# A change to a kernel

A Trainium2 kernel in raw Bass. Each change is traced through the code before it is run; then its result is given, and at the end why.

## The inputs

From the reference program:

~~~python
kernel_name = 'mk_sandwich_d1_jaxref_r8_f4ca7e'
~~~

The reference program's inputs, by name, type and shape:

~~~text
L0_attn_x: float32 [8, 512, 128]
L0_attn_w_q: float32 [16, 64, 128]
L0_attn_w_k: float32 [16, 64, 128]
L0_attn_w_v: float32 [16, 64, 128]
L0_attn_w_o: float32 [1024, 128]
L0_ffn_wqkv: float32 [2, 128, 1536]
L0_ffn_q_scale: float32 [2, 64]
L0_ffn_k_scale: float32 [2, 64]
L0_ffn_wo: float32 [2, 512, 128]
L0_ffn_ln_g: float32 [2, 128]
L0_ffn_ln_b: float32 [2, 128]
L0_ffn_w1: float32 [2, 128, 682]
L0_ffn_b1: float32 [2, 682]
L0_ffn_w2: float32 [2, 341, 128]
L0_ffn_b2: float32 [2, 128]
~~~

## The kernel

This version passes the check below. Parts that the changes do not touch are left out, as marked.

~~~python
from contextlib import ExitStack
import numpy as np
import concourse.bass as bass
from concourse import mybir
F32 = mybir.dt.float32
F32R = mybir.dt.float32r
F16 = mybir.dt.float16
BF16 = mybir.dt.bfloat16
ALU = mybir.AluOpType
ACT = mybir.ActivationFunctionType
AX = mybir.AxisListType
P = 128
BATCH, T, C = 8, 512, 128
NT = T // P
H, DK = 16, 64
PAIRS = H // 2
DEPTH = 2
# ... lines 18 to 21 left out
HID = int(C * 4 * 2 / 3)
HC = [(0, 128), (128, 128), (256, HID - 256)]
# ... lines 24 to 37 left out
def turned_end(g):
# ... lines 39 to 43 left out
    if s == 5 and 1 <= b <= BATCH:
        return [("back", b - 1)]
# ... lines 46 to 51 left out
HIGHS = {use: n for n, use in enumerate(u for u in TURNED if u[0] != "back")}
TILES = BATCH * NT
# ... lines 54 to 60 left out
def bank_uses(l):
    five, wides = [], []
    for s in LSLOTS:
# ... lines 64 to 68 left out
        five += [("back", l * BATCH + t // NT) for t in tile_at(s, -2, NT - 1)]
        five += [("ot", l * TILES + t) for t in tile_at(s, -1)]
    return five, wides
FIVES = [use for l in range(DEPTH) for use in bank_uses(l)[0]]
FIVE = {use: n for n, use in enumerate(FIVES)}
FIVE_HIGH = {use: n for n, use in enumerate(u for u in FIVES if u[0] not in ("o", "back"))}
WIDES = [use for l in range(DEPTH) for use in bank_uses(l)[1]]
WIDE = {use: n for n, use in enumerate(WIDES)}
def shifts(t):
    return (t // NT + 1) * (2 if t % NT else 1)
CSLOTS = range(-4, BATCH + 6)
CHUNKS = len(HC)
def batch_at(s, k):
# ... lines 82 to 87 stand in the diff
def sandwich(nc, x, w_q, w_k, w_v, w_o, wqkv, q_scale, k_scale, wo, ln_g, ln_b, w1, b1, w2, b2,
             ident_c, causal_c, band_c, rope_cos_c, rope_sin_c, out):
    ctx = ExitStack()
    with ctx:
        def sb(name, shape, dt=F32):
# ... lines 93 to 97 left out
        xf = sb("xf", [P, 2 * BATCH * NT, C])
        x1 = xf[:, BATCH * NT:, :]
# ... lines 100 to 107 left out
        b2c = sb("b2c", [P, DEPTH])
        bigs = sb("big", [P, 2, 4096], F32R)
        big = [bigs[:, n, :] for n in range(2)]
        mh = [big[0][:, H * C * n:H * C * (n + 1)].rearrange("p (h c) -> p h c", h=H) for n in range(2)]
# ... lines 112 to 118 left out
        xh = sb("xh", [P, NT, C])
# ... lines 120 to 125 left out
        with ExitStack() as first_stage:
# ... lines 127 to 136 left out
            xn = sa("xn", [P, NT, C])
            bk = sa("bk", [P, NT, C])
# ... lines 139 to 142 left out
        wol = [sb(f"wol_{s}", [P, LPAIRS, C], F32R) for s in ("hi", "lo")]
        w1l = [sb(f"w1_{s}", [P, 2 * HID], F32R) for s in ("hi", "lo")]
        w2l = [sb(f"w2_{s}", [P, 3, C], F32R) for s in ("hi", "lo")]
# ... lines 146 to 159 left out
        hs = sb("hs", [P, 3, NT, C])
# ... lines 161 to 177 left out
        s_lw = sem("layer_weights_loaded")
# ... lines 179 to 189 left out
        e_step, e_rstd, e_norm = sem("e_step"), sem("e_rstd"), sem("e_norm")
        b_x_hi, b_x_lo = sem("b_x_hi"), sem("b_x_lo")
        five_ps, five_hi, five_done = sem("five_ps"), sem("five_hi"), sem("five_done")
# ... lines 193 to 203 left out
        c_rows, c_copied = [sem(f"c_rows{n}") for n in range(3)], sem("c_copied")
        c_step, c_root, c_normed = sem("c_step"), sem("c_root"), sem("c_normed")
# ... lines 206 to 223 left out
        raw_q = stage[0:DK, 0:H * C].rearrange("d (h c) -> d h c", h=H)
        raw_k = stage[0:DK, H * C:2 * H * C].rearrange("d (h c) -> d h c", h=H)
# ... lines 226 to 231 left out
        raw_w2 = stage[:, 2816:2816 + 3 * C].rearrange("p (g c) -> p g c", g=3)
        @block.sync
        def _(sp):
# ... lines 235 to 246 left out
            def load(l, part):
                def layer(w, pattern="o a b -> (o a) b", **kw):
                    return w[bass.ds(l, 1)].rearrange(pattern, **kw)
                def column(v, n):
                    sp.dma_start(cols_raw[:, n:n + 1], layer(v, "o (c k) -> (o c) k", k=1)).then_inc(s_lw, 16)
                if part == 0:
                    sp.dma_start(raw_qkv, layer(wqkv)).then_inc(s_lw, 16)
                    sp.dma_start(raw_wo, layer(wo, "o (g p) c -> p (o g) c", p=P)).then_inc(s_lw, 16)
                elif part == 1:
                    sp.dma_start(raw_w1, layer(w1)).then_inc(s_lw, 16)
                    column(ln_g, 0)
                elif part == 2:
                    for n, (r0, rows) in enumerate(HC):
                        sp.dma_start(raw_w2[0:rows, n, :], layer(w2)[r0:r0 + rows, :]).then_inc(s_lw, 16)
# ... lines 261 to 263 left out
                elif part < 7:
                    for n in (2 * (part - 4), 2 * (part - 4) + 1):
                        r0, rows = HC[n % 3]
                        r0 += HID * (n // 3)
                        sp.dma_start(cols_raw[0:rows, 3 + n:4 + n],
                                     layer(b1, "o (c k) -> (o c) k", k=1)[r0:r0 + rows, :]).then_inc(s_lw, 16)
                else:
                    n = part - 7
                    row = (q_scale, k_scale)[n][bass.ds(l, 1), :]
                    sp.dma_start(qks[:, 0, n, :], row.to_broadcast([P, LD])).then_inc(s_lw, 16)
                    sp.dma_start(qks[:, 1, n, 0:LD // 2], row[:, LD // 2:].to_broadcast([P, LD // 2])).then_inc(s_lw, 16)
                    sp.dma_start(qks[:, 1, n, LD // 2:], row[:, 0:LD // 2].to_broadcast([P, LD // 2])).then_inc(s_lw, 16)
# ... lines 276 to 281 left out
            def b_shift_v(l, t):
                g = l * TILES + t
                sp.wait_ge(five_done, FIVE[("v", g)] + 1)
# ... lines 285 to 294 left out
            def local_moves(l):
                for s in LSLOTS:
# ... lines 297 to 302 left out
                    if l + 1 < DEPTH and 0 <= s - LOAD_AT < PARTS:
# ... lines 304 to 306 left out
            def c_place_rows(l, b):
                i, first = l * BATCH + b, slice(NT * b, NT * b + NT)
                sp.wait_ge(five_done, FIVE[("back", i)] + 1)
                if i >= 3:
                    sp.wait_ge(c_normed, NT * (i - 2))
                rows, loaded = hs[:, i % 3, :, :], c_rows[i % 3]
                sp.dma_start(rows[1:P, :, C // 2:], xf[0:P - 1, first, C // 2:]).then_inc(loaded, 16)
                sp.dma_start(rows[0:1, 1:NT, C // 2:], xf[P - 1:P, NT * b:NT * b + NT - 1, C // 2:]).then_inc(loaded, 16)
# ... lines 315 to 322 left out
                if g >= 3:
                    sp.wait_ge(y_ps, g - 2)
                sp.dma_start_transpose(pt[g % 3][:, :, :], parts[g % 2][:, :]).then_inc(p_turned[g % 3], 16)
            for l in range(DEPTH):
# ... lines 327 to 333 stand in the diff
            sp.wait_ge(s_out, 16 * BATCH)
        @block.gpsimd
        def _(pool):
            pool.memset(mhalf[:, :], -0.5).then_inc(pre_pool, 1)
# ... lines 338 to 355 left out
            for g in range(SLOTS):
# ... lines 357 to 366 left out
                if s == 7 and 1 <= b < BATCH:
                    here = slice(NT * (b - 1), NT * b)
                    a_root(e_step, 4 * NT * b - 2 * NT, mv, vare, rstd, e_rstd, 2 * b - 1)
                    a_normed(lambda j: bk[:, j, :], lambda j: xn[:, j, :], mv, rstd, e_norm)
                    pool.wait_ge(e_norm, 9 * b - 5)
                    pool.tensor_tensor(x1[:, here, :], x1[:, here, :], xn[:, :, :], ALU.add).then_inc(e_norm, 1)
                if s == 9 and 1 <= b < BATCH:
                    a_root(e_step, 4 * NT * b, mv, vare, rstd, e_rstd, 2 * b)
                    a_normed(lambda j: x1[:, NT * (b - 1) + j, :], lambda j: xf[:, NT * (b - 1) + j, :],
                             mv, rstd, e_norm)
            def a_last_norm(step):
# ... lines 378 to 380 left out
                elif step in (1, 2):
                    for j in (2 * step - 2, 2 * step - 1):
                        pool.tensor_scalar(xn[:, j, :], bk[:, j, :], mv[:, j, 0:1], rstd[:, j:j + 1],
                                           ALU.subtract, ALU.mult).then_inc(e_norm, 1)
                elif step == 3:
                    here = slice(NT * (b - 1), NT * b)
                    pool.wait_ge(e_norm, 9 * b - 5)
                    pool.tensor_tensor(x1[:, here, :], x1[:, here, :], xn[:, :, :], ALU.add).then_inc(e_norm, 1)
                elif step == 4:
                    a_root(e_step, 4 * NT * b, mv, vare, rstd, e_rstd, 2 * b)
                elif step in (5, 6):
                    for j in (2 * step - 10, 2 * step - 9):
                        n = NT * (b - 1) + j
                        pool.tensor_scalar(xf[:, n, :], x1[:, n, :], mv[:, j, 0:1], rstd[:, j:j + 1],
                                           ALU.subtract, ALU.mult).then_inc(e_norm, 1)
# ... lines 396 to 436 left out
            def c_copy(l, b):
                i = l * BATCH + b
                pool.wait_ge(five_done, FIVE[("back", i)] + 1)
                if i >= 3:
                    pool.wait_ge(c_normed, NT * (i - 2))
                pool.tensor_copy(hs[:, i % 3, :, 0:C // 2], xf[:, NT * b:NT * b + NT, 0:C // 2]).then_inc(c_copied, 1)
# ... lines 443 to 449 left out
            def c_inverse_root(l, b):
                i = l * BATCH + b
                pool.wait_ge(c_step, 2 * NT * (i + 1))
                if i >= 2:
                    pool.wait_ge(c_normed, NT * (i - 1))
                if i:
                    pool.wait_ge(c_root, 4 * i)
                inverse_root(c_root, i, cmv, cvare, cneg, croot[:, i % 2, :], cbias[:, i % 2, :])
            def d_inverse_root(b):
                pool.wait_ge(d_step, 2 * NT * (b + 1))
                if b >= 2:
                    pool.wait_ge(d_normed, NT * (b - 1))
                if b:
                    pool.wait_ge(d_root, 4 * b)
                inverse_root(d_root, b, dmv, dvare, dneg, droot[:, b % 2, :], dbias[:, b % 2, :])
            def c_low(l, b, n):
                i, rows = l * BATCH + b, HC[n][1]
                m = CHUNKS * i + n
# ... lines 468 to 473 stand in the diff
            pool.memset(va[:, :, 1, :, LD:LROW], 0.0).then_inc(pre_pool, 1)
            zero_gaps()
            pool.wait_ge(a_ps, BATCH)
            zero_keys()
            for l in range(DEPTH):
                if l:
                    pool.wait_ge(co_ps, BATCH * l)
# ... lines 481 to 486 stand in the diff
                    for t in tile_at(s, 0):
                        b_low(l, t, 0)
                    for t in tile_at(s, 2):
                        b_refine(l * TILES + t)
                        b_scale(l * TILES + t)
                    for t in tile_at(s, 0):
                        b_low(l, t, 1)
                    for t in tile_at(s, 3):
                        b_add(l * TILES + t)
                    if l == 0 and 2 <= s <= 5:
                        a_last_norm(s - 2)
# ... lines 498 to 525 stand in the diff
                return act.activation(dst, src, ACT.Copy)
            act.wait_ge(s_qk, 48)
            copy(ident16[:, :], ident[:, :]).then_inc(pre_act, 1)
            act.wait_ge(s_const, 32)
            act.wait_ge(s_weights, 32)
# ... lines 531 to 609 left out
            def b_five(use):
                act.wait_ge(five_ps, FIVE[use] + 1)
# ... lines 612 to 623 left out
                else:
                    copy(tail[:, :], bank[5][:, :]).then_inc(five_done, 1)
            def attention_weights(l, n):
                if not l:
                    act.wait_ge(s_lw, 16 * 21)
                    act.wait_ge(y_ps, HEADS_A if n == 3 else HEADS_A - H)
                if l:
                    act.wait_ge(five_ps, FIVE[("v", TILES * l - 1)] + 1)
                    act.wait_ge(wide_ps, WIDE[("qk", TILES * l - 1)] + 1)
                    act.wait_ge(five_ps, FIVE[("o", BATCH * l - 1)] + 1)
                if n < 3:
                    copy(wl[0][:, INNER * n:INNER * n + INNER], raw_qkv[:, INNER * n:INNER * n + INNER]).then_inc(lay_act, 1)
                else:
                    copy(wol[0][:, :, :], raw_wo).then_inc(lay_act, 1)
# ... lines 638 to 644 left out
            def c_norm(l, b):
                i = l * BATCH + b
                act.wait_ge(c_root, 4 * (i + 1))
                if i:
                    act.wait_ge(ct_ps, i)
# ... lines 650 to 655 stand in the diff
                copy(xtb[i % 2][0][:, :], wide[:, T:]).then_inc(ct_hi, 1)
            def c_gelu(l, b, n):
                i, rows = l * BATCH + b, HC[n][1]
                m = CHUNKS * i + n
                act.wait_ge(cg_ps, m + 1)
                act.activation(gel[0:rows, m % 2, :], bank[2 * (m % 2)][0:rows, :], ACT.Gelu,
                               bias=b1f[0:rows, 3 + n:4 + n]).then_inc(c_gel, 1)
            def c_high(l, b, n):
                i, rows = l * BATCH + b, HC[n][1]
                m = CHUNKS * i + n
                act.wait_ge(c_u, m + 1)
                copy(ut[i % 2][0][0:rows, n, :], ugl[0:rows, m % 2, :]).then_inc(cu_hi, 1)
            def c_tail(l, b):
                i = l * BATCH + b
                act.wait_ge(co_ps, i + 1)
                if i:
                    act.wait_ge(co_back, i)
                act.activation(tail[:, :], bank[4][:, :], ACT.Identity, bias=b2c[:, l:l + 1]).then_inc(co_sb, 1)
            def d_norm(b):
                act.wait_ge(d_root, 4 * (b + 1))
                for j in range(NT):
# ... lines 677 to 682 stand in the diff
            a_turned(FIRST[2])
            for g in range(SLOTS):
                if g + 1 < HEADS_A:
                    a_z(g + 1)
                if 1 <= g <= HEADS_A:
# ... lines 688 to 702 left out
                if 0 <= g - WEIGHTS_AT < 3:
                    attention_weights(0, g - WEIGHTS_AT)
                if g == HEADS_A + 1:
                    act.preload_act_table_set("natural_log_exp_and_others")
                    b_five(("x", 0))
                if g == HEADS_A + 5:
                    attention_weights(0, 3)
            for l in range(DEPTH):
# ... lines 711 to 716 stand in the diff
                        b_high(l, t, 0)
                    for t in tile_at(s, 2):
                        b_root(l * TILES + t)
                    for t in tile_at(s, 0):
# ... lines 721 to 732 left out
                        b_keys(l * TILES + t)
                    for t in tile_at(s, 1):
                        b_soft(l, t, 0)
                    for t in tile_at(s, -1, NT - 1):
# ... lines 737 to 783 stand in the diff
            dve.wait_ge(pre_act, 4)
            dve.tensor_tensor(wog[1][:, :, :], raw_o, wog[0][:, :, :].bitcast(F32), ALU.subtract).then_inc(pre_dve, 1)
            for n in range(4):
                dve.wait_ge(pre_act, n + 5)
# ... lines 788 to 813 left out
            def a_turned(use):
                if use[0] == "back":
# ... lines 816 to 878 left out
            def b_normed(l, t, e):
# ... lines 880 to 885 left out
                if g >= 2 and e == 0:
                    dve.wait_ge(five_ps, FIVE[("ot", g - 2)] + 1)
                dve.tensor_tensor(osb[:, g % 2, :].rearrange("p (c e n) -> p c e n", c=LPAIRS, e=2)[:, :, e, :],
                                  y[:, :, 0:LD], linv[:, e, :, None].to_broadcast([P, LPAIRS, LD]), ALU.mult).then_inc(b_norm, 1)
            def b_five(use):
                kind, n = use
                if kind == "back":
                    dve.wait_ge(five_ps, FIVE[use] + 1)
                    here = slice(NT * (n % BATCH), NT * (n % BATCH) + NT)
                    dve.tensor_tensor(xf[:, here, :], bank[5][:, :].rearrange("p (j c) -> p j c", j=NT),
                                      xf[:, here, :], ALU.add).then_inc(five_done, 1)
                    return
                dve.wait_ge(five_hi, FIVE_HIGH[use] + 1)
                if kind == "x":
# ... lines 900 to 902 left out
                    low(t[1][DK:P, 1:T], bank[5][DK:P, 0:T - 1], t[0][DK:P, 1:T]).then_inc(five_done, 1)
                elif kind == "v":
                    v = va[:, n % NT, :, :, 0:LD]
                    low(v[:, 1, :, :], bank[5][:, :].rearrange("p (h n) -> p h n", h=LH), v[:, 0, :, :]).then_inc(five_done, 1)
                else:
                    j = n % NT
                    o = [t[:, :, P * j:P * j + P] for t in ot]
                    low(o[1], bank[5][:, :].rearrange("p (c n) -> p c n", c=LPAIRS), o[0]).then_inc(five_done, 1)
            def attention_table(l, n):
                f, j = divmod(n, NT)
                if not l:
                    dve.wait_ge(s_rope, 32)
                    dve.wait_ge(s_lw, 16 * 21)
                    dve.wait_ge(y_ps, HEADS_A - H)
                if l:
                    dve.wait_ge(b_turned_b, 2 * TILES * l)
                dve.tensor_tensor(ropes[:, f, j, :, :], rope[:, f, j, :, :], qks[:, f, :, :], ALU.mult).then_inc(lay_dve, 1)
            def attention_weights(l, n):
                dve.wait_ge(lay_act, LAYER_COPIES * l + n + 1)
                if n < 3:
                    w = slice(INNER * n, INNER * n + INNER)
                    low(wl[1][:, w], raw_qkv[:, w], wl[0][:, w]).then_inc(lay_dve, 1)
                else:
                    low(wol[1][:, :, :], raw_wo, wol[0][:, :, :]).then_inc(lay_dve, 1)
# ... lines 927 to 946 left out
            def c_stats(l, b):
                i = l * BATCH + b
                dve.wait_ge(c_copied, i + 1)
                dve.wait_ge(c_rows[i % 3], 32 * (i // 3 + 1))
                if i:
                    dve.wait_ge(c_step, 2 * NT * i)
                for j in range(NT):
                    dve.bn_stats(cstats[:, j, :], hs[:, i % 3, j, :]).then_inc(c_step, 1)
                dve.wait_ge(c_step, 2 * NT * i + NT)
                if i:
                    dve.wait_ge(c_root, 4 * i)
                for j in range(NT):
                    dve.bn_aggr(cmv[:, j, :], cstats[:, j, :]).then_inc(c_step, 1)
            def c_xt(l, b):
                i = l * BATCH + b
                dve.wait_ge(ct_hi, i + 1)
                low(xtb[i % 2][1][:, :], wide[:, T:], xtb[i % 2][0][:, :]).then_inc(ct_lo, 1)
            def c_gate(l, b, n):
                i, rows = l * BATCH + b, HC[n][1]
                m = CHUNKS * i + n
                dve.wait_ge(c_gel, m + 1)
                dve.wait_ge(ca_ps, m + 1)
                if m >= 2:
                    dve.wait_ge(cu_lo, m - 1)
                dve.scalar_tensor_tensor(ugl[0:rows, m % 2, :], bank[2 * (m % 2) + 1][0:rows, :], b1f[0:rows, n:n + 1],
                                         gel[0:rows, m % 2, :], ALU.add, ALU.mult).then_inc(c_u, 1)
            def c_add(l, b):
                i, here = l * BATCH + b, slice(NT * b, NT * b + NT)
                dve.wait_ge(co_back, i + 1)
                dve.tensor_tensor(xf[:, here, :], wide[:, 0:T].rearrange("p (j c) -> p j c", j=NT),
                                  xf[:, here, :], ALU.add).then_inc(c_x, 1)
            def d_stats(b):
                dve.wait_ge(c_x, (DEPTH - 1) * BATCH + b + 1)
                if b:
                    dve.wait_ge(d_step, 2 * NT * b)
                for j in range(NT):
                    dve.bn_stats(dstats[:, j, :], xf[:, NT * b + j, :]).then_inc(d_step, 1)
                dve.wait_ge(d_step, 2 * NT * b + NT)
                if b:
                    dve.wait_ge(d_root, 4 * b)
                for j in range(NT):
                    dve.bn_aggr(dmv[:, j, :], dstats[:, j, :]).then_inc(d_step, 1)
            def d_add(b):
# ... lines 990 to 995 stand in the diff
            a_z(0)
            a_turned(FIRST[1])
            a_turned(FIRST[2])
            dve.wait_ge(s_x, 16)
            e_at = 0
            a_z(1)
            for g in range(SLOTS):
# ... lines 1003 to 1012 left out
                if 1 <= b < BATCH:
                    if s == 6:
                        if b >= 2:
                            dve.wait_ge(e_norm, 9 * b - 9)
                        dve.wait_ge(t_done, TURN[("back", b - 1)] + 1)
                        e_at = a_stats(e_step, e_at, lambda j: bk[:, j, :], stats)
                        e_at = a_aggregate(e_step, e_at, stats, mv)
                    if s == 8:
                        dve.wait_ge(e_norm, 9 * b - 4)
# ... lines 1022 to 1033 left out
                if 0 <= g - WEIGHTS_AT < NT:
                    attention_table(0, 2 * (g - WEIGHTS_AT))
                    attention_table(0, 2 * (g - WEIGHTS_AT) + 1)
                if 0 <= g - WEIGHTS_AT - NT < 3:
                    attention_weights(0, g - WEIGHTS_AT - NT)
# ... lines 1039 to 1046 left out
                if g == HEADS_A + 6:
                    attention_weights(0, 3)
            for l in range(DEPTH):
                if l:
                    dve.wait_ge(cu_lo, CHUNKS * BATCH * l)
                    dve.wait_ge(ca_ps, CHUNKS * BATCH * l)
                    for n in range(2):
# ... lines 1054 to 1059 stand in the diff
                        b_sum(l * TILES + t)
                    for t in tile_at(s, 1):
                        b_five(("v", l * TILES + t))
                    for t in tile_at(s, 3):
                        if l or t:
# ... lines 1065 to 1068 left out
                    for t in tile_at(s, -2, NT - 1):
                        b_five(("back", l * BATCH + t // NT))
# ... lines 1071 to 1083 left out
                    if l == 0 and s == 1:
                        dve.wait_ge(e_norm, 9 * BATCH - 9)
                        e_at = a_stats(e_step, e_at, lambda j: bk[:, j, :], stats)
                        e_at = a_aggregate(e_step, e_at, stats, mv)
                    if l == 0 and s == 7:
                        dve.wait_ge(e_norm, 9 * BATCH - 4)
                        e_at = a_stats(e_step, e_at, a_tile(x1, BATCH - 1), stats)
                        e_at = a_aggregate(e_step, e_at, stats, mv)
                    if l == 0 and s == 12:
# ... lines 1093 to 1134 stand in the diff
            for n in range(4):
                for k in range(4):
                    h = 4 * n + k
                    mm = pe.matmul(bank[n][:, P * k:P * k + P], raw_q[:, h, :], raw_k[:, h, :], start=True, stop=True)
                mm.then_inc(pre_pe, 1)
# ... lines 1140 to 1177 left out
            def a_turned(use):
# ... lines 1179 to 1183 left out
                elif use[0] == "back":
# ... lines 1185 to 1192 left out
                else:
                    for j in range(NT):
                        src = {"y": lambda: ysb[:, use[1] % 2, j, :, :].rearrange("p e n -> p (e n)"),
                               "x": lambda: xh[:, j, :],
                               "back": lambda: tail[:, P * j:P * j + P]}[use[0]]()
# ... lines 1198 to 1222 left out
            def five_free(use):
                if FIVE[use]:
                    pe.wait_ge(five_done, FIVE[use])
            def b_qk(l, t):
                g = l * TILES + t
                x = xtb[(g // NT) % 2]
                pe.wait_ge(five_done, FIVE[("x", g // NT)] + 1)
# ... lines 1230 to 1243 left out
            def b_scores(l, t):
# ... lines 1245 to 1256 left out
                for c in range(LPAIRS):
                    for w in range(2):
                        k0 = P * (t % NT) + LD * w
                        for n, m in ((0, 0), (0, 1), (1, 0)):
                            for e in range(2):
                                rows = slice(DK * e, DK * e + DK)
                                last = c == LPAIRS - 1 and w == 1 and n == 1
                                mm = pe.matmul(acc[e][:, P * c:P * c + P], qz[rows, g % 2, n, c, LD * w:LD * w + P],
                                               kz[rows, m, c, k0:k0 + P], start=False, stop=last)
                                if last:
                                    mm.then_inc(b_s, 1)
            def b_pv(l, t, e):
# ... lines 1269 to 1274 left out
                pe.wait_ge(five_done, FIVE[("v", g)] + 1)
# ... lines 1276 to 1286 left out
            def b_five(use):
# ... lines 1288 to 1290 left out
                if kind == "x" and n < BATCH:
                    pe.wait_ge(e_norm, 9 * (n + 1))
                elif kind == "x":
                    pe.wait_ge(c_x, n - BATCH + 1)
                elif kind == "v":
                    pe.wait_ge(lay_dve, LAYER_STEPS * (n // TILES) + ATTENTION_STEPS)
                    pe.wait_ge(five_done, FIVE[("x", n // NT)] + 1)
# ... lines 1298 to 1301 left out
                if kind == "x":
                    for j in range(NT):
                        mm = pe.transpose(bank[5][:, P * j:P * j + P], xf[:, NT * (n % BATCH) + j, :], ident[:, :])
# ... lines 1305 to 1318 left out
            def feed_bias(l):
                pe.wait_ge(s_lw, (l + 1) * 16 * 21)
                if l:
                    pe.wait_ge(co_sb, BATCH * l)
                for n in range(6):
                    r0, rows = HC[n % 3]
                    r0 += HID * (n // 3)
                    mm = pe.matmul(bank[4][0:rows, n:n + 1], raw_w1[:, r0:r0 + rows], cols_raw[:, 1:2], start=True, stop=True)
                mm.then_inc(lay_pe, 1)
            def c_turn(l, b):
                i = l * BATCH + b
                pe.wait_ge(c_normed, NT * (i + 1))
                if b == 0:
                    pe.wait_ge(b_qk_lo, 2 * TILES * (l + 1))
                if i:
                    pe.wait_ge(ct_lo, i)
                for j in range(NT):
                    mm = pe.transpose(wide[:, T + P * j:T + P * j + P], xh[:, j, :], ident[:, :])
                mm.then_inc(ct_ps, 1)
            def c_in(l, b, n):
                i, (r0, rows) = l * BATCH + b, HC[n]
                m = CHUNKS * i + n
                if n == 0:
                    pe.wait_ge(ct_lo, i + 1)
                if b == n == 0:
                    pe.wait_ge(b_exp, 2 * LPAIRS * TILES * (l + 1))
                    pe.wait_ge(lay_dve, LAYER_STEPS * (l + 1))
                if m >= 2:
                    pe.wait_ge(c_u, m - 1)
                for gate, done in ((1, cg_ps), (0, ca_ps)):
                    acc = bank[2 * (m % 2) + 1 - gate][0:rows, :]
                    three(pe, acc, cut(w1l, lambda t: t[:, HID * gate + r0:HID * gate + r0 + rows]),
                          cut(xtb[i % 2], lambda t: t[:, :])).then_inc(done, 1)
            def c_out(l, b):
                i = l * BATCH + b
                if b == 0:
                    pe.wait_ge(b_norm, 2 * TILES * (l + 1))
                if i:
                    pe.wait_ge(co_sb, i)
                for n in range(CHUNKS):
                    rows = HC[n][1]
                    pe.wait_ge(cu_lo, CHUNKS * i + n + 1)
                    mm = three(pe, bank[4][:, :], cut(w2l, lambda t: t[0:rows, n, :]),
                               cut(ut[i % 2], lambda t: t[0:rows, n, :]), start=n == 0, stop=n == CHUNKS - 1)
                mm.then_inc(co_ps, 1)
            def c_back(l, b):
                i = l * BATCH + b
                pe.wait_ge(co_sb, i + 1)
                if i:
                    pe.wait_ge(c_x, i)
# ... lines 1369 to 1374 stand in the diff
            a_turned(FIRST[2])
            a_z(1)
            a_scores(0, 0)
            for g in range(SLOTS):
# ... lines 1379 to 1393 left out
                    a_out((g - 5) // 2)
                for use in turned_end(g):
                    a_turned(use)
                if g == HEADS_A:
# ... lines 1398 to 1403 stand in the diff
                        b_turn(l, t)
                    for t in tile_at(s, -2, NT - 1):
                        b_five(("o", l * BATCH + t // NT))
                    for t in tile_at(s, -1):
# ... lines 1408 to 1417 left out
                            b_five(("x", l * BATCH + t // NT))
                    for t in tile_at(s, -2, NT - 1):
                        b_five(("back", l * BATCH + t // NT))
                    for t in tile_at(s, 1):
                        b_scores(l, t)
# ... lines 1423 to 1451 stand in the diff
    t = np.arange(T, dtype=f)
    freqs = t[:, None] * (f(1.0) / f(10000.0) ** (half / f(LD)))[None, :]
    power = (t - T // 2) / f(WINDOW // 2)
    scale = ((half + f(0.4 * LD)) / f(1.4 * LD))[None, :] ** power[:, None]
# ... lines 1456 to 1469 left out
def kernel(**inputs):
# ... lines 1471 to 1479 left out
    args.append(nc.dram_tensor("out_0", (BATCH, T, C), F32, kind="ExternalOutput").ap())
# ... lines 1481 to 1483 left out
~~~

## The check

Each version is built for the chip and then run in the instruction-level simulator with its race detector on. The run must end, and the outputs must be finite and agree with the reference within bounds. A version can fail by a data race, a semaphore race, a deadlock, NaN or inf, wrong values, a read of memory that it has not written, or a refusal by the build. The simulator fills memory that was never written with NaN and refuses most reads of bytes that still belong to an earlier tile.

## Change 1, to the kernel above

~~~diff
--- before.py
+++ after.py
@@ -82,6 +82,8 @@
     return [s + k] if 0 <= s + k < BATCH else []
 WEIGHTS_AT = HEADS_A - H + 3
 LOAD_AT, PARTS = 4, 9
+FEED_AT = TILES + 1
+AHEAD, AHEAD_AT = 3, 14
 ATTENTION_COPIES, FEED_COPIES = 4, 3
 ATTENTION_STEPS, FEED_STEPS = 2 * NT + 4, 6
 LAYER_COPIES, LAYER_STEPS = ATTENTION_COPIES + FEED_COPIES, ATTENTION_STEPS + FEED_STEPS
@@ -327,7 +329,8 @@
                 local_moves(l)
                 for s in CSLOTS:
                     for b in batch_at(s, 4):
-                        c_place_rows(l, b)
+                        if b >= AHEAD:
+                            c_place_rows(l, b)
                     for b in batch_at(s, -5):
                         if l == DEPTH - 1:
                             d_store(b)
@@ -468,6 +471,29 @@
                 pool.wait_ge(cu_hi, m + 1)
                 pool.tensor_tensor(ut[i % 2][1][0:rows, n, :], ugl[0:rows, m % 2, :],
                                    ut[i % 2][0][0:rows, n, :].bitcast(F32), ALU.subtract).then_inc(cu_lo, 1)
+            def feed_slot(l, s):
+                if l + 1 < DEPTH:
+                    for b in batch_at(s, -1):
+                        c_low(l, b, 2)
+                    for b in batch_at(s, 0):
+                        c_low(l, b, 0)
+                        c_low(l, b, 1)
+                    for b in batch_at(s, 4):
+                        c_copy(l, b)
+                    for b in batch_at(s, 3):
+                        c_inverse_root(l, b)
+                else:
+                    for b in batch_at(s, -1):
+                        c_low(l, b, 1)
+                        c_low(l, b, 2)
+                    for b in batch_at(s, -3):
+                        d_inverse_root(b)
+                    for b in batch_at(s, 4):
+                        c_copy(l, b)
+                    for b in batch_at(s, 3):
+                        c_inverse_root(l, b)
+                    for b in batch_at(s, 0):
+                        c_low(l, b, 0)
             pool.wait_ge(y_ps, HEADS_A)
             pool.memset(vsh[:, :, :, :, :], 0.0).then_inc(pre_pool, 1)
             pool.memset(va[:, :, 0, :, LD:LROW], 1.0).then_inc(pre_pool, 1)
@@ -481,6 +507,8 @@
                     zero_gaps()
                     zero_keys()
                 for s in LSLOTS:
+                    if s >= FEED_AT + CSLOTS[0]:
+                        feed_slot(l, s - FEED_AT)
                     for t in tile_at(s, 2):
                         b_rotate(l * TILES + t)
                         b_clamp(l * TILES + t)
@@ -498,28 +526,8 @@
                     if l == 0 and 8 <= s <= 10:
                         a_last_norm(s - 4)
                 for s in CSLOTS:
-                    if l + 1 < DEPTH:
-                        for b in batch_at(s, -1):
-                            c_low(l, b, 2)
-                        for b in batch_at(s, 0):
-                            c_low(l, b, 0)
-                            c_low(l, b, 1)
-                        for b in batch_at(s, 4):
-                            c_copy(l, b)
-                        for b in batch_at(s, 3):
-                            c_inverse_root(l, b)
-                    else:
-                        for b in batch_at(s, -1):
-                            c_low(l, b, 1)
-                            c_low(l, b, 2)
-                        for b in batch_at(s, -3):
-                            d_inverse_root(b)
-                        for b in batch_at(s, 4):
-                            c_copy(l, b)
-                        for b in batch_at(s, 3):
-                            c_inverse_root(l, b)
-                        for b in batch_at(s, 0):
-                            c_low(l, b, 0)
+                    if s > TILES + 1 - FEED_AT:
+                        feed_slot(l, s)
         @block.scalar
         def _(act):
             def copy(dst, src):
@@ -650,6 +658,16 @@
                 for j in range(NT):
                     act.activation(xh[:, j, :], hs[:, i % 3, j, :], ACT.Identity, bias=cbias[:, i % 2, j:j + 1],
                                    scale=croot[:, i % 2, j:j + 1]).then_inc(c_normed, 1)
+            def c_place_rows(l, b):
+                i, first = l * BATCH + b, slice(NT * b, NT * b + NT)
+                act.wait_ge(five_done, FIVE[("back", i)] + 1)
+                if l:
+                    act.wait_ge(c_normed, NT * (i - 2))
+                else:
+                    act.wait_ge(e_norm, 9 * BATCH)
+                rows, loaded = hs[:, i % 3, :, :], c_rows[i % 3]
+                act.dma_start(rows[0:1, 1:NT, C // 2:], xf[P - 1:P, NT * b:NT * b + NT - 1, C // 2:]).then_inc(loaded, 16)
+                act.dma_start(rows[1:P, :, C // 2:], xf[0:P - 1, first, C // 2:]).then_inc(loaded, 16)
             def c_xt(l, b):
                 i = l * BATCH + b
                 act.wait_ge(ct_ps, i + 1)
@@ -677,6 +695,47 @@
                     t = xf[:, NT * b + j, :]
                     act.activation(t, t, ACT.Identity, bias=dbias[:, b % 2, j:j + 1],
                                    scale=droot[:, b % 2, j:j + 1]).then_inc(d_normed, 1)
+            def feed_slot(l, s):
+                if l + 1 < DEPTH:
+                    for b in batch_at(s, 1):
+                        c_xt(l, b)
+                    for b in batch_at(s, 0):
+                        c_gelu(l, b, 0)
+                    for b in batch_at(s, -1):
+                        c_high(l, b, 2)
+                    for b in batch_at(s, 0):
+                        c_gelu(l, b, 1)
+                        c_high(l, b, 0)
+                    for b in batch_at(s, 2):
+                        c_norm(l, b)
+                    for b in batch_at(s, 0):
+                        c_gelu(l, b, 2)
+                        c_high(l, b, 1)
+                    for b in batch_at(s, -1):
+                        c_tail(l, b)
+                    if s == 0:
+                        act.wait_ge(s_lw, (l + 2) * 16 * 21)
+                    if 1 <= s <= ATTENTION_COPIES:
+                        attention_weights(l + 1, s - 1)
+                else:
+                    for b in batch_at(s, 2):
+                        c_norm(l, b)
+                    for b in batch_at(s, -1):
+                        c_high(l, b, 2)
+                    for b in batch_at(s, 0):
+                        c_gelu(l, b, 0)
+                    for b in batch_at(s, -2):
+                        c_tail(l, b)
+                    for b in batch_at(s, 0):
+                        c_gelu(l, b, 1)
+                    for b in batch_at(s, 1):
+                        c_xt(l, b)
+                    for b in batch_at(s, 0):
+                        c_high(l, b, 0)
+                        c_high(l, b, 1)
+                        c_gelu(l, b, 2)
+                    for b in batch_at(s, -4):
+                        d_norm(b)
             a_turned(FIRST[0])
             a_z(0)
             a_turned(FIRST[1])
@@ -711,6 +770,8 @@
                 if l:
                     act.preload_act_table_set("natural_log_exp_and_others")
                 for s in LSLOTS:
+                    if s >= FEED_AT + CSLOTS[0]:
+                        feed_slot(l, s - FEED_AT)
                     for t in tile_at(s, 1):
                         b_five(("v", l * TILES + t))
                     for t in tile_at(s, 0):
@@ -737,47 +798,11 @@
                         b_five(("o", l * BATCH + t // NT))
                     if s == 0:
                         feed_weights(l)
+                    if s in range(AHEAD_AT, AHEAD_AT + NT * AHEAD, NT):
+                        c_place_rows(l, (s - AHEAD_AT) // NT)
                 for s in CSLOTS:
-                    if l + 1 < DEPTH:
-                        for b in batch_at(s, 1):
-                            c_xt(l, b)
-                        for b in batch_at(s, 0):
-                            c_gelu(l, b, 0)
-                        for b in batch_at(s, -1):
-                            c_high(l, b, 2)
-                        for b in batch_at(s, 0):
-                            c_gelu(l, b, 1)
-                            c_high(l, b, 0)
-                        for b in batch_at(s, 2):
-                            c_norm(l, b)
-                        for b in batch_at(s, 0):
-                            c_gelu(l, b, 2)
-                            c_high(l, b, 1)
-                        for b in batch_at(s, -1):
-                            c_tail(l, b)
-                        if s == 0:
-                            act.wait_ge(s_lw, (l + 2) * 16 * 21)
-                        if 0 <= s < ATTENTION_COPIES:
-                            attention_weights(l + 1, s)
-                    else:
-                        for b in batch_at(s, 2):
-                            c_norm(l, b)
-                        for b in batch_at(s, -1):
-                            c_high(l, b, 2)
-                        for b in batch_at(s, 0):
-                            c_gelu(l, b, 0)
-                        for b in batch_at(s, -2):
-                            c_tail(l, b)
-                        for b in batch_at(s, 0):
-                            c_gelu(l, b, 1)
-                        for b in batch_at(s, 1):
-                            c_xt(l, b)
-                        for b in batch_at(s, 0):
-                            c_high(l, b, 0)
-                            c_high(l, b, 1)
-                            c_gelu(l, b, 2)
-                        for b in batch_at(s, -4):
-                            d_norm(b)
+                    if s > TILES + 1 - FEED_AT:
+                        feed_slot(l, s)
         @block.vector
         def _(dve):
             dve.wait_ge(s_weights, 32)
@@ -990,6 +1015,43 @@
                 here = slice(NT * b, NT * b + NT)
                 dve.wait_ge(d_normed, NT * (b + 1))
                 dve.tensor_tensor(x1[:, here, :], x1[:, here, :], xf[:, here, :], ALU.add).then_inc(d_out, 1)
+            def feed_slot(l, s):
+                if l + 1 < DEPTH:
+                    for b in batch_at(s, -1):
+                        c_gate(l, b, 2)
+                    for b in batch_at(s, 2):
+                        c_stats(l, b)
+                    for b in batch_at(s, 0):
+                        c_gate(l, b, 0)
+                    for b in batch_at(s, -3):
+                        c_add(l, b)
+                    for b in batch_at(s, 1):
+                        c_xt(l, b)
+                    for b in batch_at(s, 0):
+                        c_gate(l, b, 1)
+                    if s == 0:
+                        dve.wait_ge(s_lw, (l + 2) * 16 * 21)
+                    if 0 <= s < NT:
+                        attention_table(l + 1, 2 * s)
+                        attention_table(l + 1, 2 * s + 1)
+                    if 2 <= s <= ATTENTION_COPIES + 1:
+                        attention_weights(l + 1, s - 2)
+                else:
+                    for b in batch_at(s, -1):
+                        c_gate(l, b, 2)
+                    for b in batch_at(s, -3):
+                        d_stats(b)
+                    for b in batch_at(s, 3):
+                        c_stats(l, b)
+                    for b in batch_at(s, 0):
+                        c_gate(l, b, 0)
+                        c_gate(l, b, 1)
+                    for b in batch_at(s, 1):
+                        c_xt(l, b)
+                    for b in batch_at(s, -5):
+                        d_add(b)
+                    for b in batch_at(s, -2):
+                        c_add(l, b)
             n_at = a_stats(n_step, 0, a_tile(x1, 0), stats0)
             n_at = a_aggregate(n_step, n_at, stats0, mv0)
             a_turned(FIRST[0])
@@ -1054,6 +1116,8 @@
                         column_ahead(n)
                     dve.wait_ge(lay_dve, LAYER_STEPS * l + ATTENTION_STEPS)
                 for s in LSLOTS:
+                    if s >= FEED_AT + CSLOTS[0]:
+                        feed_slot(l, s - FEED_AT)
                     for t in tile_at(s, -1):
                         b_normed(l, t, 0)
                     for t in tile_at(s, 2):
@@ -1093,42 +1157,8 @@
                         dve.wait_ge(e_norm, 9 * BATCH)
                         dve.memset(hs[0:1, :, 0:1, C // 2:], 0.0).then_inc(pre_dve, 1)
                 for s in CSLOTS:
-                    if l + 1 < DEPTH:
-                        for b in batch_at(s, -1):
-                            c_gate(l, b, 2)
-                        for b in batch_at(s, 2):
-                            c_stats(l, b)
-                        for b in batch_at(s, 0):
-                            c_gate(l, b, 0)
-                        for b in batch_at(s, -3):
-                            c_add(l, b)
-                        for b in batch_at(s, 1):
-                            c_xt(l, b)
-                        for b in batch_at(s, 0):
-                            c_gate(l, b, 1)
-                        if s == 0:
-                            dve.wait_ge(s_lw, (l + 2) * 16 * 21)
-                        if 0 <= s < NT:
-                            attention_table(l + 1, 2 * s)
-                            attention_table(l + 1, 2 * s + 1)
-                        if 1 <= s <= ATTENTION_COPIES:
-                            attention_weights(l + 1, s - 1)
-                    else:
-                        for b in batch_at(s, -1):
-                            c_gate(l, b, 2)
-                        for b in batch_at(s, -3):
-                            d_stats(b)
-                        for b in batch_at(s, 3):
-                            c_stats(l, b)
-                        for b in batch_at(s, 0):
-                            c_gate(l, b, 0)
-                            c_gate(l, b, 1)
-                        for b in batch_at(s, 1):
-                            c_xt(l, b)
-                        for b in batch_at(s, -5):
-                            d_add(b)
-                        for b in batch_at(s, -2):
-                            c_add(l, b)
+                    if s > TILES + 1 - FEED_AT:
+                        feed_slot(l, s)
         @block.tensor
         def _(pe):
             pe.wait_ge(s_qk, 48)
@@ -1369,6 +1399,30 @@
                 for j in range(NT):
                     mm = pe.transpose(wide[:, P * j:P * j + P], tail[:, P * j:P * j + P], ident[:, :])
                 mm.then_inc(co_back, 1)
+            def feed_slot(l, s):
+                if l + 1 < DEPTH:
+                    for b in batch_at(s, 1):
+                        c_turn(l, b)
+                    for b in batch_at(s, 0):
+                        c_in(l, b, 0)
+                        c_in(l, b, 1)
+                        c_in(l, b, 2)
+                    for b in batch_at(s, -2):
+                        c_back(l, b)
+                    for b in batch_at(s, -1):
+                        c_out(l, b)
+                else:
+                    for b in batch_at(s, -3):
+                        c_back(l, b)
+                    for b in batch_at(s, 1):
+                        c_turn(l, b)
+                    for b in batch_at(s, 0):
+                        c_in(l, b, 0)
+                    for b in batch_at(s, -2):
+                        c_out(l, b)
+                    for b in batch_at(s, 0):
+                        c_in(l, b, 1)
+                        c_in(l, b, 2)
             a_turned(FIRST[0])
             a_z(0)
             a_turned(FIRST[1])
@@ -1398,6 +1452,8 @@
                     b_five(("x", 0))
             for l in range(DEPTH):
                 for s in LSLOTS:
+                    if s >= FEED_AT + CSLOTS[0]:
+                        feed_slot(l, s - FEED_AT)
                     if s == -1:
                         feed_bias(l)
                     for t in tile_at(s, 1):
@@ -1423,29 +1479,8 @@
                     for t in tile_at(s, -1):
                         b_five(("ot", l * TILES + t))
                 for s in CSLOTS:
-                    if l + 1 < DEPTH:
-                        for b in batch_at(s, 1):
-                            c_turn(l, b)
-                        for b in batch_at(s, 0):
-                            c_in(l, b, 0)
-                            c_in(l, b, 1)
-                            c_in(l, b, 2)
-                        for b in batch_at(s, -2):
-                            c_back(l, b)
-                        for b in batch_at(s, -1):
-                            c_out(l, b)
-                    else:
-                        for b in batch_at(s, -3):
-                            c_back(l, b)
-                        for b in batch_at(s, 1):
-                            c_turn(l, b)
-                        for b in batch_at(s, 0):
-                            c_in(l, b, 0)
-                        for b in batch_at(s, -2):
-                            c_out(l, b)
-                        for b in batch_at(s, 0):
-                            c_in(l, b, 1)
-                            c_in(l, b, 2)
+                    if s > TILES + 1 - FEED_AT:
+                        feed_slot(l, s)
 def rope_tables():
     f = np.float32
     half = np.arange(0, LD, 2, dtype=f)
~~~

### Trace

1. The hunks, in order:
   - Constants: `FEED_AT = TILES + 1 = 33`, `AHEAD = 3`, `AHEAD_AT = 14`.
   - sync: `c_place_rows` only for `b >= 3`.
   - gpsimd: the CSLOTS body becomes `feed_slot`, called at the top of each LSLOTS slot with `s >= FEED_AT + CSLOTS[0] = 29`, and again in CSLOTS for `s > 0`.
   - scalar: a new `c_place_rows` (two DMAs into `hs`, on `c_rows`), `feed_slot`, its calls, and row placement at slots 14, 18, 22. `attention_weights(l + 1, s - 1)` now runs at s = 1..4.
   - vector: `feed_slot`, with `attention_weights(l + 1, s - 2)` at s = 2..5. The tables stay at s = 0..3.
   - tensor: `feed_slot` (banks 0-3, `wide`, bank 4) and its calls.

2. Is each feed slot run exactly once? CSLOTS is -4..13. The CSLOTS loop keeps `s > TILES + 1 - FEED_AT = 0`, so 1..13. The LSLOTS part gives -4..-1 at 29..32 and 0 at 33, if LSLOTS ends at 33. Its definition is left out, but `tile_at(s, -2, NT - 1)` must reach tile 31, which needs s = 33, and the constant `TILES + 1` agrees. The four engines with a `feed_slot` use the same split.

3. Row placement in layer 0. The range gives slots 14, 18, 22 for b = 0, 1, 2. The add `("back", b)` is at slot 4b + 5, so 5, 9, 13, each before its placement. `act.wait_ge(e_norm, 9 * BATCH)` waits for 72; gpsimd reaches that with `a_last_norm` steps through slot 10, and those need vector's slots 1 and 7. This wait also covers `bk` and `xn`, whose bytes `hs` may reuse. The vector memset writes `hs[0:1, :, 0:1, C // 2:]`; the DMAs write row 0 only at j = 1..3, and rows 1..127. The bytes are disjoint.

4. Row placement in layer 1. i = 8, 9, 10 wait for `c_normed` 24, 28, 32. The previous users of those `hs` buffers are i = 5, 6, 7, whose norms end at exactly 24, 28, 32. These norms are earlier in scalar's own stream, so the wait can be met.

5. Can increments from two queues mix on `c_rows[n]`? For i = 3, sync waits `c_normed >= 4`. That follows `c_norm(0)`, then `c_root`, then `c_stats(0)`, which waited for 32 on `c_rows[0]`. For i = 8, scalar waits for the norm of i = 5; for i = 11, sync waits for 36, the norm of i = 8. Every group of 32 is consumed before the next starts. The Trainium skill's page on DMA says that only the full count means landed data; each buffer has its own semaphore and wait `32 * (i // 3 + 1)`, so that rule holds. Plain DMAs from the scalar queue are legal.

6. Does gpsimd block layer 0? At slot 30 it calls `c_inverse_root(0, 0)`, which waits `c_step >= 8`. Vector's `c_stats(0, 0)` is at feed s = -2, the top of slot 31. So gpsimd's `b_low(30)` waits for vector to finish slot 30. Vector's printed work there is `b_normed(29)`, the V part of tile 31 and similar; tile 29 needs gpsimd slot 29 only. `c_stats` itself needs `c_copied >= 1` (slot 29) and rows placed at 14. At slot 31 gpsimd waits for vector's top of 32, which needs tile 30 lows from gpsimd slot 30. The one-slot skew holds. The bodies at tensor lines 1408 to 1417 are left out; the printed `tile_at(s, -1)` heading fits PV of tile s - 1.

7. Slot 33 in layer 0. gpsimd waits for `c_step` 32, from `c_stats(0, 3)` at feed s = 1, after vector's slot 33. The printed gpsimd tile work at 33 is empty (t = 33, 35, 36), and the lows `c_low(0, 0, 0)` and `c_low(0, 0, 1)` come before that wait, so no cycle forms. Scalar's `c_norm(0, 2)` needs `c_root` 12, from gpsimd slot 32, which needs vector's `c_stats(0, 2)` at the top of 33; that needs `c_root` 8 from slot 31. Closed.

8. Tensor in slot 33: `c_turn(0, 1)` needs `c_normed` 8 (scalar slot 32) and `ct_lo` 1 (vector slot 32). `c_in(0, 0, 2)` needs `c_u >= 1`; vector's `c_gate(0, 0, 0)` gives it after `c_in(0, 0, 0)`. `lay_dve` must be 18, reached by the feed steps before the new tables raise it.

9. PSUM. `c_in` writes banks 0-3 at slot 33 behind `b_exp >= 2 * LPAIRS * TILES`, so all score reads have ended. `c_turn(0, 0)` writes `wide[:, T:]` at slot 32 behind `b_qk_lo >= 64`. Bank 4 is first written by `c_out` at feed s = 1 or 2, in CSLOTS, behind `b_norm`. Bank 5 keeps its order: the feed does not use it.

10. Next-layer weights. Scalar's `attention_weights(1, 0)` waits for `five_ps` of `("o", 7)`, issued in tensor's slot 33 body. Kept at s = 0, it would stand in scalar's slot 33, inside the attention loop; it now runs at s = 1, in CSLOTS. Vector's copies follow at s = 2, with `lay_act` 8. `attention_table(1, 0)` in slot 33 waits `b_turned_b >= 64`; the incrementing lines are left out, but tile 31 is turned at slot 30.

11. Buffer reuse. `c_xt(0, 1)` writes `xtb[1]` at slot 33, last read for batch 7 by Q/K and V matmuls up to slot 30; `ct_ps` comes later on the same tensor queue, and the Trainium skill's tensor page has matmuls complete in program order. `tail` is rewritten by `c_tail` at s = 1 or 2, after batch 7's transposes, through `co_ps`. `ut`, `gel` and `ugl` are written after `cg_ps`, which follows PV of tile 31. Whether they share bytes with `ot`, still read by `("o", 7)`, is in lines left out; nothing printed shows that they do.

12. Layer 1, slot 33: `c_stats(1, 3)` now needs sync's rows for i = 11. Sync issues them after `local_moves(1)`, on `c_normed` 36 from scalar's slot 31. Its printed move waits for V of at most tile 31, so it gets there.

13. No printed line leads to a fault. The riskiest new access is the `c_in` write of banks 0-3 inside the attention loop, closed by `pe.wait_ge(b_exp, ...)`; the remaining doubt is a cycle or an overlap in unprinted slot work. The forecast is a pass.

Verdict before the run: it passes the check (chance of passing: 75 in 100).

### Result

The version deadlocked.

~~~text
DeadlockException: Deadlock detected!
simulate(): machine quiescent with 48 timeline(s) still parked — deadlock:
  core 0 I-12012: parked on SemWait { wait: SyncWait { sync_type: semaphore, id: 191, ant_name: Some("c_gel"), wait_mode: sem_ge_imm, wait_value: Some(1), wait_reg: None }, receive_overhead_ns: 11 }
  core 0 I-2641: parked on SemWait { wait: SyncWait { sync_type: semaphore, id: 193, ant_name: Some("cu_hi"), wait_mode: sem_ge_imm, wait_value: Some(1), wait_reg: None }, receive_overhead_ns: 35 }
  core 0 I-26621: parked on SemWait { wait: SyncWait { sync_type: semaphore, id: 192, ant_name: Some("c_u"), wait_mode: sem_ge_imm, wait_value: Some(1), wait_reg: None }, receive_overhead_ns: 29 }
[cut]
~~~

## Trying a fix

The message, cut after three waits, shows vector's `c_gate(0, 0, 0)` on `c_gel` 1, gpsimd's `c_low(0, 0, 0)` on `cu_hi` 1 and, likely, tensor's `c_in(0, 0, 2)` on `c_u` 1. Scalar's `tile_at(s, -1, NT - 1)` puts `b_five(("o", 7))` at slot 32, where it likely waits for `five_ps`. Tensor issues that use at slot 33 through `tile_at(s, -2, NT - 1)`, but `FEED_AT = TILES + 1` now puts feed slot 0 before it. `c_in(0, 0, 2)` needs `c_u` from `c_gate`, which needs the first `c_gelu`, in scalar's slot 33: a cycle. Layer 1 has the same one. A repair must put tensor's feed slot 0 behind `("o", 7)`. Moving `FEED_AT` does this on every engine alike, mends both layers and still leaves feed slots -4 to -1 inside the attention loop.

~~~diff
--- before.py
+++ after.py
@@ -83,5 +83,5 @@
 WEIGHTS_AT = HEADS_A - H + 3
 LOAD_AT, PARTS = 4, 9
-FEED_AT = TILES + 1
+FEED_AT = TILES + 2
 AHEAD, AHEAD_AT = 3, 14
 ATTENTION_COPIES, FEED_COPIES = 4, 3
~~~

Feed slots -4 to -1 fall at 30 to 33, and the second loop takes 0 to 13, so each still runs once. Tensor's slot 33 then starts with `c_turn(0, 0)`, whose `c_normed` 4 comes from the top of scalar's slot 32, before `("o", 7)`. The new risk is vector's `c_xt(0, 0)` at slot 33: it needs scalar past `("o", 7)`, and the split of `("ot", 31)` must already be done in slot 32. The order of `FIVES` makes that likely. Chance of passing: 86 in 100.

The patched version passed the check.

The run confirms that moving feed slot 0 behind tensor's slot 33 ends the deadlock in both layers; it was not run on a chip. The patch cures the cycle and gives up the overlap of feed slot 0 with attention slot 33 on every engine. Tensor's call alone could instead stand below its `("o", ...)` loop, which no run tested. The try's "must" is too strong: of tensor's feed slot 0, only `c_in(l, 0, 2)` waits for `c_u` in the cycle, so moving that call alone behind `("o", ...)` would also break this cycle; no run tested that either. Scalar's wait, which the try calls likely, is printed as `act.wait_ge(five_ps, FIVE[use] + 1)`, but the cut message does not show scalar parked on it. The forecast's order of `("ot", 31)` was a guess at left-out lines.

## Why change 1 failed

The rule comes from the code: each engine stream passes its waits in order, so a wait is met only if its producer does not stand behind work that needs, directly or through other engines, what the waiting engine does after that wait. Before the change all feed slots ran after LSLOTS, so tensor had issued `("o", 7)` before any `c_in`. A chip would hang too, since the Trainium skill's page on debugging hangs names unsatisfiable semaphore waits as a cause.

The trace in hindsight. Step 8 went wrong. It closed `c_u >= 1` with "vector's `c_gate(0, 0, 0)` gives it after `c_in(0, 0, 0)`", as if `c_in` were all the gate needed. The gate also has `dve.wait_ge(c_gel, m + 1)`, and that leads to scalar's slot 33. The trace did not ask what scalar must finish in slot 32 first.

Step 10 held the missing half: it placed `("o", 7)` in tensor's slot 33 body. Set beside scalar's printed heading `tile_at(s, -1, NT - 1)`, one slot ahead of tensor's `tile_at(s, -2, NT - 1)`, that was enough. Step 10 saw a hazard only for weight copies kept at s = 0.

Step 2's equal split across engines says nothing of this. Step 7's "so no cycle forms" looked only at what stands before gpsimd's `c_step` wait; it did not follow the two `c_low` calls to their own `cu_hi` waits. Step 13's "No printed line leads to a fault" is false: the `five_ps`, `c_u` and `c_gel` waits and the calls that should satisfy them are in printed lines. The definitions of `tile_at` and `LSLOTS` and tensor's increment of `five_ps` are left out, and their use elsewhere shows what they do.

The patched version's pass fits step 6's one-slot skew for feed slots -4 to -1, now one attention slot later.

To carry over. When work is moved to the top of a slot in a loop skewed across engines, follow each new wait through every engine back to its source, and compare slot offsets such as `-1` and `-2` for one use. A consumer one slot ahead of its producer's body closes a cycle if the moved work above that body needs anything that the consumer does after its wait, such as its next slot.
